# A change to a kernel

A Trainium2 kernel in raw Bass. Each change is traced through the code before it is run; then its result is given, and at the end why.

## The inputs

From the reference program:

~~~python
kernel_name = 'mk_seq_postln_d1_jaxref_r8_e239b9'
~~~

The reference program's inputs, by name, type and shape:

~~~text
L0_attn_x: float32 [4, 1024, 128]
L0_attn_W_attn: float32 [384, 128]
L0_attn_b_attn: float32 [384]
L0_attn_W_proj: float32 [128, 128]
L0_attn_b_proj: float32 [128]
L0_ffn_Wr: float32 [128, 8]
L0_ffn_br: float32 [8]
L0_ffn_W1: float32 [8, 128, 512]
L0_ffn_b1: float32 [8, 512]
L0_ffn_W2: float32 [8, 512, 128]
L0_ffn_b2: float32 [8, 128]
~~~

## The kernel

This version passes the check below. Parts that the changes do not touch are left out, as marked.

~~~python
from contextlib import ExitStack
import concourse.bass as bass
from concourse import mybir
F32 = mybir.dt.float32
BF16 = mybir.dt.bfloat16
U32 = mybir.dt.uint32
I32 = mybir.dt.int32
ALU = mybir.AluOpType
ACT = mybir.ActivationFunctionType
AX = mybir.AxisListType
P = 128
B, T, C = 4, 1024, 128
NH = 16
HD = C // NH
E, H = 8, 512
QUADS = 4
HQ = NH // QUADS
TILES = T // P
N = B * T
NT = N // P
BANK = 512
PARTS = 3
GRP = 32
SHIFT_ROW = PARTS * GRP
SCALE = 1.0 / HD ** 0.5
MASKED = -1.0e30
EPS = 1e-5
STACK_DMAS = 2 * PARTS * PARTS
CHOICES = 2
JR = CHOICES * TILES
BLK = 256
BT = BLK // P
REGION = N + BLK
ROW = C + 2
NBLK = 40
NOWHERE = CHOICES * N
HC = H // P
WROW = H + HC * C + HC + C
ROWS_STEP = 16 * JR
MOST = N // BLK
ROUTE_CONSTS = 11
def max_fills():
    fills = []
    for i in range(TILES):
        keys = P * (i + 1)
        for piece, k0 in enumerate(range(0, keys, BANK)):
            w = min(BANK, keys - k0)
            per_bank = BANK // w if w <= BANK // 2 else 1
            for h0 in range(0, HQ, per_bank):
                fills.append((i, piece, h0, per_bank, k0, w))
    return fills
def exp_groups():
    groups = []
    for c in range(T // BANK):
        for j in range(BANK * (c + 1) // P):
            q0 = max(P * j, BANK * c)
            w = BANK * (c + 1) - q0
            per_bank = BANK // w if w <= BANK // 2 else 1
            groups.append((c, j, q0, w, P * j >= BANK * c, min(per_bank, HQ)))
    return groups
MAX_FILLS = max_fills()
GROUPS = exp_groups()
NMAX = len(MAX_FILLS)
NG = len(GROUPS)
FILLS = [HQ // g[5] for g in GROUPS]
FILL0 = [sum(FILLS[:g]) for g in range(NG)]
NEXP = sum(FILLS)
DIAG = [g for g in range(NG) if GROUPS[g][4]]
NDIAG = len(DIAG)
LAST_OF_CHUNK = [max(g for g in range(NG) if GROUPS[g][0] == c) for c in range(2)]
PT_SLOTS = 4
GATE_GROUP = 3
LAG = 2
RING = 3
AHEAD = 12
assert NMAX == NEXP
def taken_before(u, k):
    return u * NEXP + (k - RING if k >= RING else max(j for j in range(NEXP) if j % RING == k) - NEXP) + 1
def max_fill_beside(b, q, k):
    d, n = (1, k + AHEAD) if k + AHEAD < NMAX else (2, k + AHEAD - NMAX)
    if isinstance(b, int) and b == B - 1 and q + d >= QUADS:
        return None
    return b + (q + d) // QUADS, (q + d) % QUADS, n
SIDE = [
# ... lines 85 to 90 left out
START = ["q0+", "k0+", "q1+", "k1+", "v0+", "v1+", "mt+"]
FLUSH = ["otr1-", "ont0-", "y0-", "ont1-", "y1-", "xt0-", "xt1-", "rl-", "rk-"]
SIDE_N = sum(len(s) for s in SIDE)
def absent(b, q, job):
    if isinstance(b, int) and b == 0:
        return job.endswith("-") and (q == 0 or job == "rk-")
    if isinstance(b, int) and b == B - 1:
        return job.endswith("+") and (job != "mt+" or q == QUADS - 1)
    return False
SIDE_ORDER = ([("start", 0, job) for job in START]
              + [(b, q, job) for b in range(B) for q in range(QUADS) for _, job in SIDE[q] if not absent(b, q, job)]
              + [("flush", 0, job) for job in FLUSH])
def side_at(b, q, job):
    if isinstance(b, int):
        return SIDE_ORDER.index((b, q, job))
    return b * SIDE_N + (SIDE_ORDER.index((1, q, job)) - SIDE_N)
def flush_at(job):
    return SIDE_ORDER.index(("flush", 0, job))
def wait_apart(eng, true_by_now, *waits):
    values = [v if isinstance(v, int) else eng.to_reg(v) for _, v in waits]
    eng.wait_ge(*true_by_now)
    for (sem, _), value in zip(waits, values):
        eng.wait_ge(sem, value)
def own_copy(eng, value):
    if isinstance(value, int):
        return value
    register = eng.alloc_register(f"copy_{eng.engine.name}")
    eng.reg_mov(register, value)
    return eng.snap(register)
def attention(nc, ctx, x, xT, ropeT, wqkvT, bqk, bv_rows, wpT, bp_rows, wr, br_rows, x1_dram, rows_dram, carry, table):
    def sb(name, shape, dt):
        return ctx.enter_context(nc.sbuf_tensor(name, shape, dt))
    def ps(name, shape, dt):
        return ctx.enter_context(nc.psum_tensor(name, shape, dt))
    def sem(name):
        return ctx.enter_context(nc.semaphore(name))
# ... lines 127 to 137 left out
    minus_half = sb("minus_half", [P, TILES], F32)
# ... lines 139 to 150 left out
    shift = sb("shift", [P, PARTS, HQ, TILES], BF16)
# ... lines 152 to 158 left out
    stats = sb("stats", [P, TILES, 6], F32)
    mv = sb("mv", [P, TILES, 2], F32)
    var_e = sb("var_e", [P, TILES], F32)
    rstd = sb("rstd", [P, TILES], F32)
# ... lines 163 to 175 left out
    rows = sb("rows", [P, CHOICES, TILES, ROW], F32)
# ... lines 177 to 230 left out
    ln_step = sem("ln_step")
    var_ready = sem("var_ready")
    rstd_done = sem("rstd_done")
# ... lines 234 to 249 left out
    NCONST = 8
    CONSTS_IN = (const_in, 16 * NCONST)
    CHUNKS = [(c, which) for c in range(T // BANK) for which in range(2)]
    block = ctx.enter_context(nc.Block())
    @block.sync
    def _(sp):
        for dst, src in ((w_qkv, wqkvT), (rope, ropeT), (b_qk, bqk), (b_v, bv_rows), (w_p, wpT), (b_p, bp_rows),
                         (w_r, wr), (b_r, br_rows)):
            if dst is rope:
                sp.dma_start(x_t[:, :], xT[:, 0:T]).then_inc(x_t_in, 16)
            sp.dma_start(dst[:, :], src).then_inc(const_in, 16)
        def stack(b, q):
            first = isinstance(b, int) and b == 0
# ... lines 263 to 269 left out
            for i in range(PARTS):
                for j in range(PARTS):
                    r = GRP * i + HD * j
                    sp.dma_start(q_st[q][r:r + HD, :, :], parts[rows, 0, i, :]).then_inc(stacked[q], 16)
                    sp.dma_start(k_st[q][r:r + HD, :, :], parts[rows, 1, j, :]).then_inc(stacked[q], 16)
        def shift_rows(b, q, at):
            sp.wait_ge(side_free, at + 1)
            sp.dma_start(q_st[q][SHIFT_ROW:SHIFT_ROW + PARTS, :, :], shift_t[:, :]).then_inc(shift_in, 16)
        def store_x1(b, n):
            wait_apart(sp, CONSTS_IN, (x1_ready, n))
            sp.dma_start(x1_dram[bass.ds(b * T, T), :].rearrange("(i p) c -> p i c", p=P), x1[:, :, :])\
              .then_inc(x1_out, 16)
        def load_rows(b):
            waits = [(x1_out, 16 * b + 16)]
            if not (isinstance(b, int) and b == 0):
                waits += [(scattered, ROWS_STEP * b)]
            wait_apart(sp, CONSTS_IN, *waits)
            for r in range(CHOICES):
                sp.dma_start(rows[:, r, :, 0:C], x1_dram[bass.ds(b * T, T), :].rearrange("(i p) c -> p i c", p=P))\
                  .then_inc(rows_in, 16)
        def unit(b, q):
# ... lines 291 to 294 left out
            if q == 1:
                if not absent(b, q, "q0+"):
                    wait_apart(sp, CONSTS_IN, (side_full, side_at(b, 0, "otr0")))
                    sp.dma_start(x_t[:, :], xT[:, bass.ds((b + 1) * T, T)]).then_inc(x_t_in, 16)
                    stack(b + 1, 0)
                if not absent(b, q, "rk-"):
# ... lines 301 to 332 left out
    def vfill_at(b):
        if isinstance(b, int) and b == 0:
            return START.index("v1+")
        return side_at(b - 1, 3, "v1+")
    @block.gpsimd
    def _(pool):
        pool.memset(ident[:, :], 0.0).then_inc(const_set, 1)
        pool.memset(causal[:, :], 0.0).then_inc(const_set, 1)
        pool.memset(minus_half[:, :], -0.5).then_inc(const_set, 1)
        pool.memset(zero[:, :], 0.0).then_inc(const_set, 1)
        pool.wait_ge(const_set, 4)
# ... lines 344 to 349 left out
        def rest_of(b, which, c):
            n = 4 * b + 2 * c + which
            cols = slice(BANK * c, BANK * (c + 1))
            pool.wait_ge(high_part, n + 1)
            pool.tensor_tensor(rest[:, which, cols], qk[:, which, cols], parts[:, which, 0, cols], ALU.subtract)\
                .then_inc(rest_done, 1)
        def low_part(b, which, c):
            n = 4 * b + 2 * c + which
            cols = slice(BANK * c, BANK * (c + 1))
            pool.wait_ge(mid_part, n + 1)
            pool.tensor_tensor(parts[:, which, 2, cols], rest[:, which, cols], parts[:, which, 1, cols],
                               ALU.subtract).then_inc(split, 1)
        def split_shift(u, u_parity):
            old = neg[:, u_parity, 0, :, :]
# ... lines 364 to 366 left out
            wait_apart(pool, CONSTS_IN, *waits)
            pool.tensor_copy(shift[:, 0, :, :], old).then_inc(shift_step, 1)
            pool.wait_ge(shift_step, 3 * u + 1)
            pool.tensor_tensor(neg_r[:, :, :], old, shift[:, 0, :, :], ALU.subtract)\
                .then_inc(shift_step, 1)
            wait_apart(pool, CONSTS_IN, (shift_step, 3 * u + 2))
            pool.tensor_copy(shift[:, 1, :, :], neg_r[:, :, :]).then_inc(shift_step, 1)
            pool.wait_ge(shift_step, 3 * u + 3)
            pool.tensor_tensor(shift[:, 2, :, :], neg_r[:, :, :], shift[:, 1, :, :], ALU.subtract)\
                .then_inc(shift_split, 1)
        def copy_v(b, q, at):
            first = isinstance(b, int) and b == 0
            wait_apart(pool, CONSTS_IN, (side_free, at + 1),
                       (v_aug_set, 2) if first else (pv_done, (4 * b + q - 3) * NG))
            pool.tensor_copy(v_aug[:, q, :, :, 0:HD],
                             v_st[:, :, GRP * q:GRP * (q + 1)].rearrange("p i (h d) -> p i h d", d=HD))\
                .then_inc(v_ready, 1)
        def mask_weights(u, g):
            c, j, q0, w, _, _ = GROUPS[g]
            wait_apart(pool, CONSTS_IN, (exp_done, u * NEXP + FILL0[g] + FILLS[g]))
            view = pt[:, g % PT_SLOTS, :, 0:P]
            pool.affine_select(out=view, in_=view, compare_op=ALU.is_ge, fill=0.0, base=0,
                               pattern=[[0, HQ], [1, P]], channel_multiplier=-1).then_inc(masked, 1)
        def inverse_std(n):
            pool.wait_ge(var_ready, n + 1)
            half = slice(0, TILES)
            pool.tensor_tensor(rstd[:, :], var_e[:, :], minus_half[:, :], ALU.pow).then_inc(rstd_done, 1)
        def scatter(b, columns):
            wait_apart(pool, CONSTS_IN, (row_ready, b + 1), (rows_in, 16 * CHOICES * (b + 1)))
            for j in columns:
                pool.indirect_dma_start(rows_dram[:, :], bass.IndirectOffsetOnAxis(ap=row_i[:, j:j + 1], axis=0),
                                        rows[:, j // TILES, j % TILES, :], None).then_inc(scattered, 16)
        def unit(b, q):
            u = 4 * b + q
# ... lines 401 to 429 left out
        for c, which in CHUNKS:
# ... lines 431 to 437 left out
        pool.iota(iota_e[:, :], pattern=[[1, E]], base=0, channel_multiplier=0,
                  allow_small_or_imprecise_dtypes=True).then_inc(route_const, 1)
        pool.iota(dest[:, :].rearrange("p (r i) -> p r i", r=CHOICES), pattern=[[N, CHOICES], [P, TILES]], base=0,
                  channel_multiplier=1, allow_small_or_imprecise_dtypes=True).then_inc(route_const, 1)
        pool.iota(carry[:, :], pattern=[[REGION, E]], base=0, channel_multiplier=0,
                  allow_small_or_imprecise_dtypes=True).then_inc(route_const, 1)
        pool.memset(ones[:, :], 1.0).then_inc(route_const, 1)
        pool.memset(hot[:, 0, :], 0.0).then_inc(route_const, 1)
        pool.iota(first_row[:, :], pattern=[[REGION, E]], base=0, channel_multiplier=0,
                  allow_small_or_imprecise_dtypes=True).then_inc(route_const, 1)
        pool.iota(steps_m[:, :], pattern=[[BLK, MOST]], base=0, channel_multiplier=0,
                  allow_small_or_imprecise_dtypes=True).then_inc(route_const, 1)
        pool.iota(block_no[:, :], pattern=[[1, NBLK]], base=0, channel_multiplier=0,
                  allow_small_or_imprecise_dtypes=True).then_inc(route_const, 1)
        pool.memset(pad[:, :, :], 0.0).then_inc(route_const, 1)
        pool.wait_ge(route_const, 9)
# ... lines 454 to 467 left out
    def _(act):
        def exps(u, g):
            c, j, q0, w, _, per_bank = GROUPS[g]
            slot = g % PT_SLOTS
            for k in range(FILLS[g]):
                f = u * NEXP + FILL0[g] + k
                if k == 0 and not (isinstance(u, int) and u == 0 and g < PT_SLOTS):
                    act.wait_ge(pv_done, u * NG + g - PT_SLOTS + 1)
                act.wait_ge(exp_full, f + 1)
                act.activation(pt[:, slot, k * per_bank:(k + 1) * per_bank, 0:w],
                               ring_exp[(FILL0[g] + k) % RING][:, 0:per_bank * w].rearrange("p (h w) -> p h w", w=w),
                               ACT.Exp, scale=SCALE).then_inc(exp_done, 1)
        def take_o(u, c):
            act.wait_ge(pv_done, u * NG + LAST_OF_CHUNK[c] + 1)
            act.activation(o_t[:, c, :], o_bank[:, :], ACT.Copy).then_inc(o_taken, 1)
        def copy_out(dst, at):
            act.wait_ge(side_full, at + 1)
            act.activation(dst, side[:, :].rearrange("p (i t) -> p i t", t=P), ACT.Copy).then_inc(side_free, 1)
        def middle_part(b, c, which):
            cols = slice(BANK * c, BANK * (c + 1))
            act.wait_ge(rest_done, 4 * b + 2 * c + which + 1)
            act.activation(parts[:, which, 1, cols], rest[:, which, cols], ACT.Copy).then_inc(mid_part, 1)
        def side_job(job, at):
            if job[:3] == "ont":
                copy_out(on_t[:, :, :], at)
            if job[:2] == "xt":
                half = int(job[2])
                copy_out(x1_t[:, 4 * half:4 * half + 4, :], at)
        def gate_exp(b):
            act.wait_ge(diff_done, b + 1)
            act.activation(ex[:, :], diff[:, :], ACT.Exp).then_inc(ex_done, 1)
        def unit(b, q):
            u = 4 * b + q
            for g in range(NG):
# ... lines 502 to 511 left out
                if q == 1 and 4 <= g < 8 and not absent(b, q, "q0+"):
                    middle_part(b + 1, *CHUNKS[g - 4])
        act.wait_ge(const_set, 4)
        for q in range(1, QUADS):
            for st in (q_st[q][:, :, :], k_st[q][0:SHIFT_ROW, :, :]):
                rows = st.shape[0]
                ins = act.activation(st.rearrange("p h t -> p (h t)").bitcast(F32),
                                     zero[0:rows, :].to_broadcast([rows, HQ * T // 2]), ACT.Copy)
            ins.then_inc(q_clear_act, 1)
            if q == 1:
                for c, which in CHUNKS:
# ... lines 523 to 537 left out
    def _(dve):
        def reduce_fill(b, q, n):
# ... lines 540 to 544 left out
            dve.tensor_reduce(neg[:, q % 2, piece, h0:h0 + heads, i],
                              ring_max[n % RING][:, 0:heads * w].rearrange("p (h w) -> p h w", w=w),
                              AX.X, ALU.max, negate=True).then_inc(max_taken, 1)
            if n == NMAX - 1:
                dve.wait_ge(max_taken, (u + 1) * NMAX)
                late = neg[:, q % 2, 0, :, TILES // 2:]
                dve.tensor_tensor(late, late, neg[:, q % 2, 1, :, TILES // 2:], ALU.min).then_inc(neg_done, 1)
        def side_job(b, q, job, at):
            name = job.rstrip("+-")
            dve.wait_ge(side_full, at + 1)
            if name in ("q0", "q1", "k0", "k1"):
# ... lines 556 to 561 left out
                dve.scalar_tensor_tensor(out=qk[:, which, cols], in0=side[:, :], scalar=b_qk[:, which:which + 1],
                                         in1=rope[:, cols], op0=ALU.add, op1=ALU.mult).then_inc(side_free, 1)
                dve.wait_ge(side_free, at + 1)
                dve.tensor_copy(parts[:, which, 0, cols], qk[:, which, cols]).then_inc(high_part, 1)
            elif name in ("v0", "v1"):
# ... lines 567 to 569 left out
                dve.tensor_tensor(v_st[:, 4 * c:4 * c + 4, :], side[:, :].rearrange("p (i c) -> p i c", c=C),
                                  b_v[:, :].unsqueeze(1).to_broadcast([P, 4, C]), ALU.add).then_inc(side_free, 1)
            elif name == "mt":
                u = 4 * b + q
# ... lines 574 to 585 left out
            elif name in ("y0", "y1"):
# ... lines 587 to 590 left out
                dve.tensor_tensor(res[:, tiles, :], side[:, :].rearrange("p (i c) -> p i c", c=C),
                                  x_res[:, tiles, :], ALU.add).then_inc(side_free, 1)
                dve.wait_ge(side_free, at + 1)
                for i in range(4):
                    dve.bn_stats(stats[:, 4 * half + i, :], res[:, 4 * half + i, :]).then_inc(ln_step, 1)
                wait_apart(dve, CONSTS_IN, (ln_step, step + 4))
                for i in range(4):
                    dve.bn_aggr(mv[:, 4 * half + i, :], stats[:, 4 * half + i, :]).then_inc(ln_step, 1)
                if half == 1:
                    dve.wait_ge(ln_step, step + 8)
                    dve.tensor_scalar(var_e[:, :], mv[:, :, 1], EPS, None, ALU.add).then_inc(var_ready, 1)
        def normalise(b, half):
            if half == 0:
                dve.wait_ge(rstd_done, b + 1)
                if not (isinstance(b, int) and b == 0):
                    dve.wait_ge(x1_out, 16 * b)
            for i in range(4 * half, 4 * half + 4):
                ins = dve.tensor_scalar(x1[:, i, :], res[:, i, :], mv[:, i, 0:1], rstd[:, i:i + 1],
                                        ALU.subtract, ALU.mult)
            ins.then_inc(x1_ready, 1)
        def take_logits(b, at):
            dve.wait_ge(side_full, at + 1)
            dve.tensor_tensor(logits[:, :, :],
                              side[:, 0:TILES * E].rearrange("p (i e) -> p i e", e=E),
                              b_r[:, :].unsqueeze(1).to_broadcast([P, TILES, E]), ALU.add).then_inc(side_free, 1)
        def top_two(b):
            dve.wait_ge(route_const, ROUTE_CONSTS)
            dve.wait_ge(side_free, (side_at(b + 1, 0, "rl-") if not (isinstance(b, int) and b == B - 1)
                                    else flush_at("rl-")) + 1)
            for i in range(TILES):
                dve.max(top[:, i, :], logits[:, i, :]).then_inc(top_step, 1)
            dve.wait_ge(top_step, 2 * TILES * b + TILES)
            dve.tensor_tensor(diff[:, :], top[:, :, 1], top[:, :, 0], ALU.subtract).then_inc(diff_done, 1)
        def one_hots(b):
            for i in range(TILES):
                dve.max_index(topi[:, i, :], top[:, i, :], logits[:, i, :]).then_inc(top_step, 1)
            dve.wait_ge(top_step, 2 * TILES * (b + 1))
            dve.tensor_copy(topf[:, :].rearrange("p (r i) -> p i r", r=CHOICES), topi[:, :, 0:CHOICES])\
               .then_inc(gate_step, 1)
            dve.wait_ge(gate_step, 5 * b + 1)
            dve.tensor_tensor(hot[:, 1:, :], topf[:, :].unsqueeze(2).to_broadcast([P, JR, E]),
                              iota_e[:, :].unsqueeze(1).to_broadcast([P, JR, E]), ALU.is_equal).then_inc(hot_done, 1)
        def gates(b):
            dve.wait_ge(ex_done, b + 1)
            dve.tensor_scalar(den[:, :], ex[:, :], 1.0, None, ALU.add).then_inc(gate_step, 1)
            if not (isinstance(b, int) and b == 0):
                dve.wait_ge(scattered, ROWS_STEP * b)
                dve.wait_ge(dest_step, b)
            dve.wait_ge(gate_step, 5 * b + 2)
            dve.reciprocal(rows[:, 0, :, C], den[:, :]).then_inc(gate_step, 1)
            dve.wait_ge(gate_step, 5 * b + 3)
            dve.tensor_tensor(rows[:, 1, :, C], rows[:, 0, :, C], ex[:, :], ALU.mult).then_inc(gate_step, 1)
            dve.tensor_copy(rows[:, :, :, C + 1], dest[:, :].rearrange("p (r i) -> p r i", r=CHOICES))\
               .then_inc(gate_step, 1)
        def row_numbers(b, at):
            dve.wait_ge(side_full, at + 1)
            dve.tensor_tensor(place[:, :, :], side[:, 0:JR * E].rearrange("p (j e) -> p j e", e=E),
                              carry[:, :].unsqueeze(1).to_broadcast([P, JR, E]), ALU.add).then_inc(place_step, 1)
            dve.wait_ge(place_step, 3 * b + 1)
            dve.tensor_tensor(carry[:, :], carry[:, :], side[:, JR * E:(JR + 1) * E], ALU.add).then_inc(side_free, 1)
            dve.tensor_tensor(place[:, :, :], place[:, :, :], hot[:, 1:, :], ALU.mult).then_inc(place_step, 1)
            dve.wait_ge(place_step, 3 * b + 2)
            dve.tensor_reduce(row_f[:, :], place[:, :, :], AX.X, ALU.add).then_inc(place_step, 1)
            dve.wait_ge(gate_step, 5 * b + 5)
            dve.tensor_scalar(dest[:, :], dest[:, :], float(T), None, ALU.add).then_inc(dest_step, 1)
            dve.wait_ge(place_step, 3 * b + 3)
            dve.tensor_copy(row_i[:, :], row_f[:, :]).then_inc(row_ready, 1)
        def block_tables():
            dve.wait_ge(side_free, len(SIDE_ORDER))
            dve.tensor_tensor(count[:, :], carry[:, :], first_row[:, :], ALU.subtract).then_inc(tab_step, 1)
            dve.tensor_copy(carry_i[:, :], carry[:, :]).then_inc(carry_done, 1)
            dve.wait_ge(tab_step, 1)
            dve.tensor_tensor(over[:, :, :], count[:, :].unsqueeze(2).to_broadcast([P, E, MOST]),
                              steps_m[:, :].unsqueeze(1).to_broadcast([P, E, MOST]), ALU.is_gt).then_inc(tab_step, 1)
            dve.wait_ge(tab_step, 2)
            dve.tensor_reduce(blocks[:, :], over[:, :, :], AX.X, ALU.add).then_inc(tab_step, 1)
            dve.wait_ge(tab_step, 3)
            dve.tensor_copy(ends[:, 0, :], blocks[:, :]).then_inc(tab_step, 1)
            at = 4
            for n in range(3):
                src, dst, by = n % 2, 1 - n % 2, 1 << n
                dve.wait_ge(tab_step, at)
                dve.tensor_copy(ends[:, dst, 0:by], ends[:, src, 0:by]).then_inc(tab_step, 1)
                dve.tensor_tensor(ends[:, dst, by:], ends[:, src, by:], ends[:, src, :E - by], ALU.add)\
                   .then_inc(tab_step, 1)
# ... lines 676 to 681 left out
            dve.tensor_tensor(past_end[:, :, :], past[:, :, :], ends[:, 1, :].unsqueeze(1).to_broadcast(blocks_shape),
                              ALU.mult).then_inc(tab_step, 1)
            dve.tensor_reduce(expert_f[:, :], past[:, :, :], AX.X, ALU.add).then_inc(tab_step, 1)
            dve.wait_ge(tab_step, at + 3)
            dve.tensor_reduce(start_f[:, :], past_end[:, :, :], AX.X, ALU.max).then_inc(tab_step, 1)
            dve.tensor_scalar(used[:, :], expert_f[:, :], float(E), float(BLK), ALU.is_lt, ALU.mult).then_inc(tab_step, 1)
            dve.tensor_scalar(table[:, 0, :], expert_f[:, :], float(E - 1), float(P), ALU.min, ALU.mult)\
               .then_inc(tab_step, 1)
            dve.wait_ge(tab_step, at + 6)
            dve.tensor_tensor(nth[:, :], block_no[:, :], start_f[:, :], ALU.subtract).then_inc(tab_step, 1)
            dve.wait_ge(tab_step, at + 7)
            dve.tensor_tensor(nth[:, :], nth[:, :], used[:, :], ALU.mult).then_inc(tab_step, 1)
            dve.tensor_scalar(row0_f[:, :], expert_f[:, :], float(REGION), None, ALU.mult).then_inc(tab_step, 1)
            dve.wait_ge(tab_step, at + 9)
            dve.tensor_tensor(table[:, 1, :], row0_f[:, :], nth[:, :], ALU.add).then_inc(tab_step, 1)
        def run_side(b, q, job, at):
            if job == "rk-":
# ... lines 699 to 773 left out
        def fill_exp(u, q, g, k):
            c, j, q0, w, _, per_bank = GROUPS[g]
            s = FILL0[g] + k
            if s == 0:
                pe.wait_ge(shift_in, 16 * (u + 1))
            if not (isinstance(u, int) and u == 0 and s < RING):
                pe.wait_ge(exp_done, taken_before(u, s))
            for h in range(per_bank):
                last = pe.matmul(ring_exp[s % RING][:, h * w:(h + 1) * w],
                                 k_st[q][0:SHIFT_ROW + PARTS, k * per_bank + h, P * j:P * (j + 1)],
                                 q_st[q][0:SHIFT_ROW + PARTS, k * per_bank + h, q0:q0 + w], start=True, stop=True)
            last.then_inc(exp_full, 1)
# ... lines 786 to 878 left out
        pe.wait_ge(const_set, 7)
        for job in START[:-1]:
            side_job(0, 0, job, START.index(job))
        for n in range(NMAX):
            fill_max(0, 0, n)
        for n in range(AHEAD):
            fill_max(0, 1, n)
        side_job(0, 0, "mt+", START.index("mt+"))
        for q in range(QUADS):
            unit(0, q, 0)
        with pe.Fori(1, B - 1) as b:
            b_max = own_copy(pe, b)
            for q in range(QUADS):
                unit(b, q, b_max)
        for q in range(QUADS):
            unit(B - 1, q, B - 1)
        for g in range(NG - LAG, NG):
            values(4 * B - 1, 3, g)
        for job in FLUSH:
            run_side(B, 0, job, flush_at(job))
def experts(nc, ctx, x1_dram, rows_dram, y_dram, table, w_all, out):
    def sb(name, shape, dt):
        return ctx.enter_context(nc.sbuf_tensor(name, shape, dt))
    def ps(name, shape, dt):
        return ctx.enter_context(nc.psum_tensor(name, shape, dt))
    def sem(name):
        return ctx.enter_context(nc.semaphore(name))
    SLOTS = 8
    CT = BANK // P
    NC = NT // CT
    ident = sb("ident2", [P, P], F32)
    w = sb("w", [P, SLOTS, WROW], F32)
    xin = sb("xin", [P, SLOTS, BT, ROW], F32)
    dest_i = sb("dest_i", [P, SLOTS, BT], U32)
    xt = sb("xt", [P, 2, BLK], F32)
    hid = sb("hid", [P, 2, HC, BLK], F32)
    y_sum = sb("y_sum", [P, 2, BT, C], F32)
    y_gated = sb("y_gated", [P, SLOTS, BT, C], F32)
    x_fin = sb("x_fin", [P, 2, CT, C], F32)
    y_fin = sb("y_fin", [P, 2, CHOICES, CT, C], F32)
    acc = sb("acc", [P, 2, CT, C], F32)
    stats = sb("stats2", [P, CT, 6], F32)
    mv = sb("mv2", [P, CT, 2], F32)
    var_e = sb("var_e2", [P, CT], F32)
    rstd = sb("rstd2", [P, CT], F32)
    minus_half = sb("minus_half2", [P, CT], F32)
    y_out = sb("y_out", [P, 2, CT, C], F32)
    hp = [ps(f"hp{i}", [P, BANK], F32) for i in range(4)]
    yp = [ps(f"yp{i}", [P, BANK], F32) for i in range(2)]
    tp = [ps(f"tp{i}", [P, BANK], F32) for i in range(2)]
    const_set = sem("const_set2")
    w_in = [sem(f"w_in{s}") for s in range(SLOTS)]
    rows_in = [sem(f"block_in{s}") for s in range(SLOTS)]
    x_turned = sem("x_turned")
    xt_done = sem("xt_done")
    hp_full = sem("hp_full")
    hid_done = sem("hid_done")
    yp_full = sem("yp_full")
    y_summed = sem("y_summed")
    dest_done = sem("dest_done")
    y_ready = sem("y_ready")
    y_written = [sem(f"y_written{s}") for s in range(SLOTS)]
    fin_in = [sem(f"fin_in{s}") for s in range(2)]
    acc_step = sem("acc_step")
    ln_step = sem("ln_step2")
    var_ready = sem("var_ready2")
    rstd_done = sem("rstd_done2")
    out_ready = sem("out_ready")
    out_stored = sem("out_stored")
    block = ctx.enter_context(nc.Block())
    @block.sync
    def _(sp):
        def load(i, s):
            wrow = sp.value_load(table[0:1, 0, bass.ds(i, 1)], min_val=0, max_val=P * (E - 1))
            sp.dma_start(w[:, s, :], w_all[bass.ds(wrow, P), :]).then_inc(w_in[s], 16)
            row = sp.value_load(table[0:1, 1, bass.ds(i, 1)], min_val=0, max_val=REGION * E)
            sp.dma_start(xin[:, s, :, :], rows_dram[bass.ds(row, BLK), :].rearrange("(j p) c -> p j c", p=P))\
              .then_inc(rows_in[s], 16)
        for s in range(SLOTS):
            load(s, s)
        with sp.Fori(1, NBLK // SLOTS) as g:
            for s in range(SLOTS):
                sp.wait_ge(y_ready, SLOTS * (g - 1) + s + 1)
                load(SLOTS * g + s, s)
        def load_fin(c, slot):
            src = bass.ds(c * BANK, BANK)
            sp.dma_start(x_fin[:, slot, :, :], x1_dram[src, :].rearrange("(i p) c -> p i c", p=P))\
              .then_inc(fin_in[slot], 16)
            for r in range(CHOICES):
                sp.dma_start(y_fin[:, slot, r, :, :],
                             y_dram[bass.ds(c * BANK + r * N, BANK), :].rearrange("(i p) c -> p i c", p=P))\
                  .then_inc(fin_in[slot], 16)
        for s in range(SLOTS):
            sp.wait_ge(y_written[s], 16 * BT * (NBLK // SLOTS))
        load_fin(0, 0)
        load_fin(1, 1)
        def store(c, s):
            sp.wait_ge(out_ready, c + 1)
            sp.dma_start(out[bass.ds(c * BANK, BANK), :].rearrange("(i p) c -> p i c", p=P), y_out[:, s, :, :])\
              .then_inc(out_stored, 16)
        with sp.Fori(0, NC // 2 - 1) as c2:
            for s in range(2):
                c = 2 * c2 + s
                store(c, s)
                load_fin(c + 2, s)
        for s in range(2):
            store(NC - 2 + s, s)
        sp.wait_ge(out_stored, 16 * NC)
    @block.gpsimd
    def _(pool):
        pool.memset(minus_half[:, :], -0.5).then_inc(const_set, 1)
        pool.memset(ident[:, :], 0.0).then_inc(const_set, 1)
        pool.wait_ge(const_set, 2)
        pool.affine_select(out=ident[:, :], in_=ident[:, :], compare_op=ALU.not_equal, fill=1.0, base=0,
                           pattern=[[-1, P]], channel_multiplier=1).then_inc(const_set, 1)
        with pool.Fori(0, NBLK // SLOTS) as g:
            for s in range(SLOTS):
                wait_apart(pool, (const_set, 3), (y_ready, SLOTS * g + s + 1))
                for j in range(BT):
                    pool.indirect_dma_start(y_dram[:, :], bass.IndirectOffsetOnAxis(ap=dest_i[:, s, j:j + 1], axis=0),
                                            y_gated[:, s, j, :], None,
                                            bounds_check=NOWHERE - 1, oob_is_err=False).then_inc(y_written[s], 16)
        with pool.Fori(0, NC) as c:
            pool.wait_ge(var_ready, c + 1)
            pool.tensor_tensor(rstd[:, :], var_e[:, :], minus_half[:, :], ALU.pow).then_inc(rstd_done, 1)
    @block.scalar
    def _(act):
        def take_x(i, s):
            act.wait_ge(x_turned, i + 1)
            act.activation(xt[:, s % 2, :], tp[s % 2][:, 0:BLK], ACT.Copy).then_inc(xt_done, 1)
        def take_hidden(i, s):
            for k in range(HC):
                if k % 2 == 0:
                    act.wait_ge(hp_full, 2 * i + k // 2 + 1)
                act.activation(hid[:, s % 2, k, :], hp[2 * (s % 2) + k // 2][:, BLK * (k % 2):BLK * (k % 2 + 1)],
                               ACT.Relu, bias=w[:, s, H + HC * C + k:H + HC * C + k + 1]).then_inc(hid_done, 1)
        take_x(0, 0)
        with act.Fori(0, NBLK // SLOTS - 1) as g:
            for s in range(SLOTS):
                i = SLOTS * g + s
                take_x(i + 1, s + 1)
                take_hidden(i, s)
        for s in range(SLOTS):
            i = NBLK - SLOTS + s
            if s < SLOTS - 1:
                take_x(i + 1, s + 1)
            take_hidden(i, s)
    @block.vector
    def _(dve):
        dve.wait_ge(const_set, 3)
        def finish(g, i, s):
            if not (isinstance(g, int) and g == 0):
                dve.wait_ge(y_written[s], 16 * BT * g)
            dve.wait_ge(rows_in[s], 16 * (g + 1))
            dve.tensor_copy(dest_i[:, s, :], xin[:, s, :, C + 1]).then_inc(dest_done, 1)
            dve.wait_ge(yp_full, i + 1)
            dve.tensor_tensor(y_sum[:, s % 2, :, :], yp[s % 2][:, 0:BT * C].rearrange("p (j c) -> p j c", c=C),
                              w[:, s, H + HC * C + HC:].unsqueeze(1).to_broadcast([P, BT, C]), ALU.add)\
               .then_inc(y_summed, 1)
            dve.wait_ge(y_summed, i + 1)
            dve.wait_ge(dest_done, i + 1)
            dve.tensor_tensor(y_gated[:, s, :, :], y_sum[:, s % 2, :, :],
                              xin[:, s, :, C:C + 1].to_broadcast([P, BT, C]), ALU.mult).then_inc(y_ready, 1)
        for s in range(SLOTS):
            finish(0, s, s)
        with dve.Fori(1, NBLK // SLOTS) as g:
            for s in range(SLOTS):
                finish(g, SLOTS * g + s, s)
        def chunk(c2, c, s):
            dve.wait_ge(fin_in[s], 16 * (1 + CHOICES) * (c2 + 1))
            dve.tensor_tensor(acc[:, s, :, :], x_fin[:, s, :, :], y_fin[:, s, 0, :, :], ALU.add).then_inc(acc_step, 1)
            dve.wait_ge(acc_step, 2 * c + 1)
            dve.tensor_tensor(acc[:, s, :, :], acc[:, s, :, :], y_fin[:, s, 1, :, :], ALU.add).then_inc(acc_step, 1)
            dve.wait_ge(acc_step, 2 * c + 2)
            for k in range(CT):
                dve.bn_stats(stats[:, k, :], acc[:, s, k, :]).then_inc(ln_step, 1)
            wait_apart(dve, (const_set, 3), (ln_step, 8 * c + 4))
            for k in range(CT):
                dve.bn_aggr(mv[:, k, :], stats[:, k, :]).then_inc(ln_step, 1)
            dve.wait_ge(ln_step, 8 * c + 8)
            dve.tensor_scalar(var_e[:, :], mv[:, :, 1], EPS, None, ALU.add).then_inc(var_ready, 1)
            dve.wait_ge(rstd_done, c + 1)
            if not (isinstance(c2, int) and c2 == 0):
                dve.wait_ge(out_stored, 16 * (c - 1))
            for k in range(CT):
                ins = dve.tensor_scalar(y_out[:, s, k, :], acc[:, s, k, :], mv[:, k, 0:1], rstd[:, k:k + 1],
                                        ALU.subtract, ALU.mult)
            ins.then_inc(out_ready, 1)
        for s in range(2):
            chunk(0, s, s)
        with dve.Fori(1, NC // 2) as c2:
            for s in range(2):
                chunk(c2, 2 * c2 + s, s)
    @block.tensor
    def _(pe):
        def turn(g, i, s):
            pe.wait_ge(rows_in[s], 16 * (g + 1))
            for j in range(BT):
                ins = pe.transpose(tp[s % 2][:, P * j:P * (j + 1)], xin[:, s, j, 0:C], ident[:, :])
            ins.then_inc(x_turned, 1)
        def up(g, i, s):
            pe.wait_ge(w_in[s], 16 * (g + 1))
            pe.wait_ge(xt_done, i + 1)
            if not (isinstance(i, int) and i < 2):
                pe.wait_ge(hid_done, HC * (i - 1))
            for k in range(HC):
                ins = pe.matmul(hp[2 * (s % 2) + k // 2][:, BLK * (k % 2):BLK * (k % 2 + 1)],
                                w[:, s, P * k:P * (k + 1)], xt[:, s % 2, :], start=True, stop=True)
                if k % 2:
                    ins.then_inc(hp_full, 1)
        def down(i, s):
            pe.wait_ge(hid_done, HC * (i + 1))
            if not (isinstance(i, int) and i < 2):
                pe.wait_ge(y_summed, i - 1)
            for j in range(BT):
                for k in range(HC):
                    ins = pe.matmul(yp[s % 2][:, C * j:C * (j + 1)], hid[:, s % 2, k, P * j:P * (j + 1)],
                                    w[:, s, H + C * k:H + C * (k + 1)], start=k == 0, stop=k == HC - 1)
            ins.then_inc(yp_full, 1)
        def step(g, s):
            i = SLOTS * g + s
            if s < SLOTS - 1:
                turn(g, i + 1, s + 1)
            elif not (isinstance(g, int) and g == NBLK // SLOTS - 1):
                turn(g + 1, i + 1, 0)
            up(g, i, s)
            if not (isinstance(i, int) and i == 0):
                down(i - 1, (s - 1) % SLOTS)
        pe.wait_ge(const_set, 3)
        turn(0, 0, 0)
        for s in range(SLOTS):
            step(0, s)
        with pe.Fori(1, NBLK // SLOTS - 1) as g:
            for s in range(SLOTS):
                step(g, s)
        for s in range(SLOTS):
            step(NBLK // SLOTS - 1, s)
        down(NBLK - 1, SLOTS - 1)
def program(nc, x, xT, ropeT, wqkvT, bqk, bv_rows, wpT, bp_rows, wr, br_rows, w_all, out):
    x1_dram = nc.dram_tensor("x1_dram", (N, C), F32, kind="Internal").ap()
    rows_dram = nc.dram_tensor("rows_dram", (REGION * E + BLK, ROW), F32, kind="Internal").ap()
    y_dram = nc.dram_tensor("y_dram", (CHOICES * N, C), F32, kind="Internal").ap()
    with ExitStack() as outer:
        carry = outer.enter_context(nc.sbuf_tensor("carry", [P, E], F32))
        table = outer.enter_context(nc.sbuf_tensor("table", [P, 2, NBLK], I32))
        with ExitStack() as ctx:
            attention(nc, ctx, x, xT, ropeT, wqkvT, bqk, bv_rows, wpT, bp_rows, wr, br_rows, x1_dram, rows_dram,
                      carry, table)
        with ExitStack() as ctx:
            experts(nc, ctx, x1_dram, rows_dram, y_dram, table, w_all, out)
def rope_rows():
    import numpy as np
    theta = (np.float32(1.0) / np.float32(10000.0) ** (
        np.float32(2.0) * np.arange(0, HD // 2, dtype=np.float32) / np.float32(HD))).astype(np.float32)
    ang = np.arange(1, T + 1, dtype=np.float32)[None, :] * theta[:, None]
    f = (np.cos(ang) + np.sin(ang)).astype(np.float32)
    f = np.concatenate([f, f], axis=0)
    return np.tile(np.repeat(f, HQ, axis=0), (QUADS, 1))
def kernel(**inputs):
    import numpy as np
    import concourse.bacc as bacc
    from concourse.bass_utils import run_bass_kernel_spmd
    a = {k: np.asarray(v) for k, v in inputs.items()}
    x = a["L0_attn_x"].reshape(N, C)
    def by_channel(w):
        return w.reshape(QUADS, HQ, HD, -1).transpose(0, 2, 1, 3).reshape(C, -1)
    wq, wk, wv = a["L0_attn_W_attn"].reshape(3, C, C)
    bq, bk, bv = a["L0_attn_b_attn"].reshape(3, C)
# ... lines 1147 to 1166 left out
    args = [nc.dram_tensor(f"in_{k}", v.shape, F32, kind="ExternalInput").ap() for k, v in arrays.items()]
    out = nc.dram_tensor("out_0", (N, C), F32, kind="ExternalOutput").ap()
# ... lines 1169 to 1172 left out
~~~

## The check

Each version is built for the chip and then run in the instruction-level simulator with its race detector on. The run must end, and the outputs must be finite and agree with the reference within bounds. A version can fail by a data race, a semaphore race, a deadlock, NaN or inf, wrong values, a read of memory that it has not written, or a refusal by the build. The simulator fills memory that was never written with NaN and refuses most reads of bytes that still belong to an earlier tile.

## Change 1, to the kernel above

~~~diff
--- before.py
+++ after.py
@@ -32,7 +32,7 @@
 BT = BLK // P
 REGION = N + BLK
 ROW = C + 2
-NBLK = 40
+NBLK = (CHOICES * N + E * (BLK - 1)) // BLK
 NOWHERE = CHOICES * N
 HC = H // P
 WROW = H + HC * C + HC + C
@@ -906,6 +906,8 @@
     SLOTS = 8
     CT = BANK // P
     NC = NT // CT
+    GROUPS_OF_BLOCKS = NBLK // SLOTS
+    LAST = NBLK % SLOTS
     ident = sb("ident2", [P, P], F32)
     w = sb("w", [P, SLOTS, WROW], F32)
     xin = sb("xin", [P, SLOTS, BT, ROW], F32)
@@ -914,13 +916,15 @@
     hid = sb("hid", [P, 2, HC, BLK], F32)
     y_sum = sb("y_sum", [P, 2, BT, C], F32)
     y_gated = sb("y_gated", [P, SLOTS, BT, C], F32)
-    x_fin = sb("x_fin", [P, 2, CT, C], F32)
-    y_fin = sb("y_fin", [P, 2, CHOICES, CT, C], F32)
+    x_fin = sb("x_fin", [P, NT, C], F32)
+    y_fin = sb("y_fin", [P, CHOICES, NT, C], F32)
+    y_pair = sb("y_pair", [P, 2, CT, C], F32)
     acc = sb("acc", [P, 2, CT, C], F32)
     stats = sb("stats2", [P, CT, 6], F32)
-    mv = sb("mv2", [P, CT, 2], F32)
-    var_e = sb("var_e2", [P, CT], F32)
-    rstd = sb("rstd2", [P, CT], F32)
+    mv = sb("mv2", [P, 2, CT, 2], F32)
+    var_e = sb("var_e2", [P, 2, CT], F32)
+    rstd = sb("rstd2", [P, 2, CT], F32)
+    shift = sb("shift2", [P, 2, CT], F32)
     minus_half = sb("minus_half2", [P, CT], F32)
     y_out = sb("y_out", [P, 2, CT, C], F32)
     hp = [ps(f"hp{i}", [P, BANK], F32) for i in range(4)]
@@ -938,14 +942,24 @@
     dest_done = sem("dest_done")
     y_ready = sem("y_ready")
     y_written = [sem(f"y_written{s}") for s in range(SLOTS)]
-    fin_in = [sem(f"fin_in{s}") for s in range(2)]
-    acc_step = sem("acc_step")
+    x_in = sem("x_in")
+    y_in = [sem(f"y_in{c}") for c in range(NC)]
+    pair_done = sem("pair_done")
+    acc_done = sem("acc_done")
     ln_step = sem("ln_step2")
     var_ready = sem("var_ready2")
     rstd_done = sem("rstd_done2")
+    shift_done = sem("shift_done")
     out_ready = sem("out_ready")
     out_stored = sem("out_stored")
     block = ctx.enter_context(nc.Block())
+    def load_results(eng, r):
+        for s in range(SLOTS):
+            eng.wait_ge(y_written[s], 16 * BT * (GROUPS_OF_BLOCKS + (s < LAST)))
+        for c in range(NC):
+            rows = slice(N * r + BANK * c, N * r + BANK * (c + 1))
+            eng.dma_start(y_fin[:, r, CT * c:CT * (c + 1), :], y_dram[rows, :].rearrange("(i p) c -> p i c", p=P))\
+               .then_inc(y_in[c], 16)
     @block.sync
     def _(sp):
         def load(i, s):
@@ -956,33 +970,21 @@
               .then_inc(rows_in[s], 16)
         for s in range(SLOTS):
             load(s, s)
-        with sp.Fori(1, NBLK // SLOTS) as g:
-            for s in range(SLOTS):
+        def refill(g, slots):
+            for s in range(slots):
                 sp.wait_ge(y_ready, SLOTS * (g - 1) + s + 1)
                 load(SLOTS * g + s, s)
-        def load_fin(c, slot):
-            src = bass.ds(c * BANK, BANK)
-            sp.dma_start(x_fin[:, slot, :, :], x1_dram[src, :].rearrange("(i p) c -> p i c", p=P))\
-              .then_inc(fin_in[slot], 16)
-            for r in range(CHOICES):
-                sp.dma_start(y_fin[:, slot, r, :, :],
-                             y_dram[bass.ds(c * BANK + r * N, BANK), :].rearrange("(i p) c -> p i c", p=P))\
-                  .then_inc(fin_in[slot], 16)
-        for s in range(SLOTS):
-            sp.wait_ge(y_written[s], 16 * BT * (NBLK // SLOTS))
-        load_fin(0, 0)
-        load_fin(1, 1)
-        def store(c, s):
-            sp.wait_ge(out_ready, c + 1)
-            sp.dma_start(out[bass.ds(c * BANK, BANK), :].rearrange("(i p) c -> p i c", p=P), y_out[:, s, :, :])\
-              .then_inc(out_stored, 16)
-        with sp.Fori(0, NC // 2 - 1) as c2:
+        with sp.Fori(1, GROUPS_OF_BLOCKS) as g:
+            refill(g, SLOTS)
+        refill(GROUPS_OF_BLOCKS, LAST)
+        sp.dma_start(x_fin[:, :, :], x1_dram.rearrange("(i p) c -> p i c", p=P)).then_inc(x_in, 16)
+        load_results(sp, 0)
+        with sp.Fori(0, NC // 2) as c2:
             for s in range(2):
                 c = 2 * c2 + s
-                store(c, s)
-                load_fin(c + 2, s)
-        for s in range(2):
-            store(NC - 2 + s, s)
+                sp.wait_ge(out_ready, CT * (c + 1))
+                sp.dma_start(out[bass.ds(c * BANK, BANK), :].rearrange("(i p) c -> p i c", p=P), y_out[:, s, :, :])\
+                  .then_inc(out_stored, 16)
         sp.wait_ge(out_stored, 16 * NC)
     @block.gpsimd
     def _(pool):
@@ -991,16 +993,31 @@
         pool.wait_ge(const_set, 2)
         pool.affine_select(out=ident[:, :], in_=ident[:, :], compare_op=ALU.not_equal, fill=1.0, base=0,
                            pattern=[[-1, P]], channel_multiplier=1).then_inc(const_set, 1)
-        with pool.Fori(0, NBLK // SLOTS) as g:
-            for s in range(SLOTS):
+        def scatter(g, slots):
+            for s in range(slots):
                 wait_apart(pool, (const_set, 3), (y_ready, SLOTS * g + s + 1))
                 for j in range(BT):
                     pool.indirect_dma_start(y_dram[:, :], bass.IndirectOffsetOnAxis(ap=dest_i[:, s, j:j + 1], axis=0),
                                             y_gated[:, s, j, :], None,
                                             bounds_check=NOWHERE - 1, oob_is_err=False).then_inc(y_written[s], 16)
-        with pool.Fori(0, NC) as c:
+        with pool.Fori(0, GROUPS_OF_BLOCKS) as g:
+            scatter(g, SLOTS)
+        scatter(GROUPS_OF_BLOCKS, LAST)
+        def chunk(c, s):
+            pool.wait_ge(y_in[c], 16 * CHOICES)
+            if c >= 2:
+                pool.wait_ge(acc_done, c - 1)
+            tiles = slice(CT * c, CT * (c + 1))
+            pool.tensor_tensor(y_pair[:, s, :, :], y_fin[:, 0, tiles, :], y_fin[:, 1, tiles, :], ALU.add)\
+                .then_inc(pair_done, 1)
+        def inverse_std(c, s):
             pool.wait_ge(var_ready, c + 1)
-            pool.tensor_tensor(rstd[:, :], var_e[:, :], minus_half[:, :], ALU.pow).then_inc(rstd_done, 1)
+            pool.tensor_tensor(rstd[:, s, :], var_e[:, s, :], minus_half[:, :], ALU.pow).then_inc(rstd_done, 1)
+        for c in range(NC):
+            chunk(c, c % 2)
+            if c >= 1:
+                inverse_std(c - 1, (c - 1) % 2)
+        inverse_std(NC - 1, (NC - 1) % 2)
     @block.scalar
     def _(act):
         def take_x(i, s):
@@ -1013,16 +1030,29 @@
                 act.activation(hid[:, s % 2, k, :], hp[2 * (s % 2) + k // 2][:, BLK * (k % 2):BLK * (k % 2 + 1)],
                                ACT.Relu, bias=w[:, s, H + HC * C + k:H + HC * C + k + 1]).then_inc(hid_done, 1)
         take_x(0, 0)
-        with act.Fori(0, NBLK // SLOTS - 1) as g:
-            for s in range(SLOTS):
+        def group(g, slots, more):
+            for s in range(slots):
                 i = SLOTS * g + s
-                take_x(i + 1, s + 1)
+                if more or s < slots - 1:
+                    take_x(i + 1, s + 1)
                 take_hidden(i, s)
-        for s in range(SLOTS):
-            i = NBLK - SLOTS + s
-            if s < SLOTS - 1:
-                take_x(i + 1, s + 1)
-            take_hidden(i, s)
+        with act.Fori(0, GROUPS_OF_BLOCKS) as g:
+            group(g, SLOTS, True)
+        group(GROUPS_OF_BLOCKS, LAST, False)
+        load_results(act, 1)
+        def normalise(c2, s):
+            c = 2 * c2 + s
+            act.wait_ge(shift_done, c + 1)
+            if not (isinstance(c2, int) and c2 == 0):
+                act.wait_ge(out_stored, 16 * (c - 1))
+            for k in range(CT):
+                act.activation(y_out[:, s, k, :], acc[:, s, k, :], ACT.Identity, bias=shift[:, s, k:k + 1],
+                               scale=rstd[:, s, k:k + 1]).then_inc(out_ready, 1)
+        for s in range(2):
+            normalise(0, s)
+        with act.Fori(1, NC // 2) as c2:
+            for s in range(2):
+                normalise(c2, s)
     @block.vector
     def _(dve):
         dve.wait_ge(const_set, 3)
@@ -1041,34 +1071,39 @@
                               xin[:, s, :, C:C + 1].to_broadcast([P, BT, C]), ALU.mult).then_inc(y_ready, 1)
         for s in range(SLOTS):
             finish(0, s, s)
-        with dve.Fori(1, NBLK // SLOTS) as g:
+        with dve.Fori(1, GROUPS_OF_BLOCKS) as g:
             for s in range(SLOTS):
                 finish(g, SLOTS * g + s, s)
-        def chunk(c2, c, s):
-            dve.wait_ge(fin_in[s], 16 * (1 + CHOICES) * (c2 + 1))
-            dve.tensor_tensor(acc[:, s, :, :], x_fin[:, s, :, :], y_fin[:, s, 0, :, :], ALU.add).then_inc(acc_step, 1)
-            dve.wait_ge(acc_step, 2 * c + 1)
-            dve.tensor_tensor(acc[:, s, :, :], acc[:, s, :, :], y_fin[:, s, 1, :, :], ALU.add).then_inc(acc_step, 1)
-            dve.wait_ge(acc_step, 2 * c + 2)
+        for s in range(LAST):
+            finish(GROUPS_OF_BLOCKS, SLOTS * GROUPS_OF_BLOCKS + s, s)
+        def statistics(c, s):
+            dve.wait_ge(pair_done, c + 1)
+            if not (isinstance(c, int) and c < 2):
+                dve.wait_ge(out_ready, CT * (c - 1))
+            dve.tensor_tensor(acc[:, s, :, :], y_pair[:, s, :, :], x_fin[:, bass.ds(CT * c, CT), :], ALU.add)\
+               .then_inc(acc_done, 1)
+            dve.wait_ge(acc_done, c + 1)
             for k in range(CT):
                 dve.bn_stats(stats[:, k, :], acc[:, s, k, :]).then_inc(ln_step, 1)
             wait_apart(dve, (const_set, 3), (ln_step, 8 * c + 4))
             for k in range(CT):
-                dve.bn_aggr(mv[:, k, :], stats[:, k, :]).then_inc(ln_step, 1)
+                dve.bn_aggr(mv[:, s, k, :], stats[:, k, :]).then_inc(ln_step, 1)
             dve.wait_ge(ln_step, 8 * c + 8)
-            dve.tensor_scalar(var_e[:, :], mv[:, :, 1], EPS, None, ALU.add).then_inc(var_ready, 1)
+            dve.tensor_scalar(var_e[:, s, :], mv[:, s, :, 1], EPS, None, ALU.add).then_inc(var_ready, 1)
+        def shifts(c, s):
             dve.wait_ge(rstd_done, c + 1)
-            if not (isinstance(c2, int) and c2 == 0):
-                dve.wait_ge(out_stored, 16 * (c - 1))
-            for k in range(CT):
-                ins = dve.tensor_scalar(y_out[:, s, k, :], acc[:, s, k, :], mv[:, k, 0:1], rstd[:, k:k + 1],
-                                        ALU.subtract, ALU.mult)
-            ins.then_inc(out_ready, 1)
-        for s in range(2):
-            chunk(0, s, s)
+            dve.scalar_tensor_tensor(out=shift[:, s, :], in0=mv[:, s, :, 0], scalar=-1.0, in1=rstd[:, s, :],
+                                     op0=ALU.mult, op1=ALU.mult).then_inc(shift_done, 1)
+        dve.wait_ge(x_in, 16)
+        statistics(0, 0)
+        statistics(1, 1)
+        shifts(0, 0)
         with dve.Fori(1, NC // 2) as c2:
-            for s in range(2):
-                chunk(c2, 2 * c2 + s, s)
+            statistics(2 * c2, 0)
+            shifts(2 * c2 - 1, 1)
+            statistics(2 * c2 + 1, 1)
+            shifts(2 * c2, 0)
+        shifts(NC - 1, 1)
     @block.tensor
     def _(pe):
         def turn(g, i, s):
@@ -1095,12 +1130,10 @@
                     ins = pe.matmul(yp[s % 2][:, C * j:C * (j + 1)], hid[:, s % 2, k, P * j:P * (j + 1)],
                                     w[:, s, H + C * k:H + C * (k + 1)], start=k == 0, stop=k == HC - 1)
             ins.then_inc(yp_full, 1)
-        def step(g, s):
+        def step(g, s, more=True):
             i = SLOTS * g + s
-            if s < SLOTS - 1:
-                turn(g, i + 1, s + 1)
-            elif not (isinstance(g, int) and g == NBLK // SLOTS - 1):
-                turn(g + 1, i + 1, 0)
+            if more:
+                turn(g + (s + 1) // SLOTS, i + 1, (s + 1) % SLOTS)
             up(g, i, s)
             if not (isinstance(i, int) and i == 0):
                 down(i - 1, (s - 1) % SLOTS)
@@ -1108,12 +1141,12 @@
         turn(0, 0, 0)
         for s in range(SLOTS):
             step(0, s)
-        with pe.Fori(1, NBLK // SLOTS - 1) as g:
+        with pe.Fori(1, GROUPS_OF_BLOCKS) as g:
             for s in range(SLOTS):
                 step(g, s)
-        for s in range(SLOTS):
-            step(NBLK // SLOTS - 1, s)
-        down(NBLK - 1, SLOTS - 1)
+        for s in range(LAST):
+            step(GROUPS_OF_BLOCKS, s, s < LAST - 1)
+        down(NBLK - 1, LAST - 1)
 def program(nc, x, xT, ropeT, wqkvT, bqk, bv_rows, wpT, bp_rows, wr, br_rows, w_all, out):
     x1_dram = nc.dram_tensor("x1_dram", (N, C), F32, kind="Internal").ap()
     rows_dram = nc.dram_tensor("rows_dram", (REGION * E + BLK, ROW), F32, kind="Internal").ap()
~~~

### Trace

1. The diff in order.
 - `NBLK` becomes a formula, which resizes `table` and the block loops. `GROUPS_OF_BLOCKS` and `LAST` are new.
 - SBUF: `x_fin` and `y_fin` hold all tokens; `y_pair` and `shift2` are new; `mv`, `var_e`, `rstd` get two slots.
 - Semaphores: `fin_in` and `acc_step` go; `x_in`, `y_in[c]`, `pair_done`, `acc_done`, `shift_done` come.
 - `load_results` is run by SP (r=0) and ACT (r=1).
 - SP: `refill`, one `x_fin` load, a plain store loop.
 - Pool: `scatter` with a tail, `chunk`, `inverse_std`.
 - ACT: `group` with a tail, `normalise`.
 - DVE: a `finish` tail, `statistics`, `shifts`.
 - PE: `step(..., more)`, tail steps, `down(NBLK - 1, LAST - 1)`.

2. Block count. (2·4096 + 8·255)//256 = 10232//256 = 39. So there are 4 whole groups and `LAST` = 7. Are 39 blocks enough? The sum of ceil(n_e/256) over 8 experts with total 8192 is at most floor(10232/256) = 39, so no used block is lost. An unused block takes `expert_f` = 8 and row 8·REGION, and `rows_dram` has BLK rows from there. The largest table index is 38, inside [P, 2, 39]. The middle of `block_tables` and the padding writes are left out; the printed shapes follow `NBLK`.

3. Space. Per partition: w 36992, xin 8320, x_fin 16384, y_fin 32768, hid 8192, y_gated 8192, y_pair, acc and y_out 4096 each, xt and y_sum 2048 each, plus small tiles. That is about 128 KB, far below the roughly 208 KiB usable. PSUM is unchanged. The semaphore growth is under a dozen.

4. SP loads. `Fori(1, 4)` refills groups 1 to 3; `refill(4, 7)` loads blocks 32..38 after `y_ready` 25..31. Block 32 in slot 0 overwrites block 24, whose DVE `y_gated` was increment 25; that result follows `yp_full`, hence PE and ACT use of `w` and `xin`. Slots 0..6 finish with `rows_in` and `w_in` at 80, slot 7 at 64.

5. PE. In the loop at g=3, s=7, `turn(3 + 1, 32, 0)` waits `rows_in[0]` ≥ 80, matching the fifth load. That load needs `y_ready` 25, from `down(24)`, issued at step 25, earlier than step 31: no cycle. Tail: s=0..5 turn blocks 33..38, s=6 turns none, and `down(38, 6)` closes. Slot parity holds as 8g+s has the parity of s. Does turn(i+1) overwrite a live `tp`? `up(i-1)` already waited `xt_done` ≥ i, so `take_x(i-1)` has finished.

6. ACT blocks. `take_x(0,0)`, then 32 iterations take x 1..32, then the tail takes 33..38: 39 in total, against 39 turns. Hidden runs 0..38, and `hid_done` reaches 156, which `down(38)` awaits. At s=7 the argument s+1 = 8 is used only modulo 2.

7. DVE and Pool blocks. The tail `finish(4, 32 + s, s)` waits `y_written[s]` ≥ 16·2·4 = 128: exactly four earlier groups of two DMAs, with the fifth not yet issuable. Pool scatters 39 blocks. `load_results` waits 160 for s<7 and 128 for s=7; these are full totals on both SP and ACT, so all of `y_dram` has landed before either reads it.

8. Is `y_in[c]`, incremented from two queues, ambiguous? SP and ACT each add 16 and Pool waits 32, the whole count. The Trainium skill's page on DMA says only the full count means landed; here the full count of both is needed. `x_in` has one DMA and one wait at 16. `x1_dram` was complete for SP: `load_rows(3)` needs `x1_out` ≥ 64. Its call is in left-out lines, but those lines are untouched.

9. WAR on `y_pair`. Pool chunk c≥2 waits `acc_done` ≥ c-1, meaning statistics(c-2) has read that slot. RAW: DVE waits `pair_done` ≥ c+1.

10. WAR on `acc`. `statistics(2)` waits `out_ready` ≥ 4, all four activations of chunk 0; `statistics(7)` waits 24, chunks 0..5. The DVE's own readers of chunk c-2 finished before their shift released ACT. `acc_done` ≥ c+1 guards the bn_stats reads.

11. Single-buffered `stats`: statistics(c) starts bn_stats after the DVE has waited `ln_step` ≥ 8(c-1)+8, so the old bn_aggr reads are over. Each chunk adds 8, and the waits 8c+4 and 8c+8 are exact.

12. Can Pool overwrite `rstd[s]` while ACT still scales with it? `inverse_std(c)` waits `var_ready` ≥ c+1, incremented after `statistics(c)` waited `out_ready` ≥ 4(c-1), after normalise(c-2). Closed transitively; `shift` is covered by the same wait, as shifts(c) follows statistics(c). `mv[s]` and `var_e[s]` were consumed through shifts(c-2) and `inverse_std(c-2)`, both before `out_ready` 4(c-1).

13. ACT's reads in `normalise`: `shift_done` ≥ c+1 follows the DVE wait on `rstd_done` ≥ c+1 and on `acc_done`. The value is rstd·acc - mean·rstd, with `shift` = (mean·-1)·rstd, the same normalisation. The Trainium skill's ScalarE page allows per-partition scale and bias pointers and lists identity among the cheap filler functions of every set. All engines' new operands sit in SBUF at partition 0; the two-input DVE operations thus start in one quadrant.

14. Deadlock trial of the tail. Pool: chunk0, chunk1, inv0, chunk2 (acc 1), inv1, chunk3 (acc 2), inv2. DVE: stat0, stat1, shift0 (rstd 1), stat2 (pair 3, out 4), shift1 (rstd 2), stat3 (pair 4, out 8), shift2. ACT: norm0 after shift 1, norm1 after shift 2, norm2 after shift 3 and `out_stored` 16. stat2 needs chunk2 and norm0, neither needing stat2; stat3 needs chunk3 (acc 2, already met) and norm1 (shift1, already issued). The last trip c2=3 does stat6, shift5, stat7, shift6, then shift7 with inv7. `pair_done`, `acc_done`, `var_ready`, `rstd_done` and `shift_done` end at 8; `out_ready` ends at 32 and SP waits up to 32.

15. `y_out` reuse. `out_stored` ≥ 16(c-1) with store c-1 possibly also in flight shares one semaphore between two DMAs. The Trainium skill warns that completion is not FIFO per queue, so on silicon partial counts could mix. For the check, the removed DVE wait had the identical threshold, with store(c-1) equally issuable then; both stores still come from SP. The pattern is carried over rather than created, leaving residual risk.

16. Dynamic forms: `x_fin[:, bass.ds(CT * c, CT), :]` reaches tiles 28..31 at c=7, in bounds. Register-valued waits back to back already occur in `finish`. Whether the builder objects to a register offset on a DVE operand is not shown by the printed lines.

17. Weighing: every new buffer has a writer and a counted wait. The riskiest new access is ACT's read of `rstd[:, s, k:k+1]` against Pool's rewrite, closed by `dve.wait_ge(out_ready, CT * (c - 1))` ahead of `var_ready`. The shared `out_stored` count and the dynamic DVE operand remain as small doubts. The forecast is that it passes.

Verdict before the run: it passes the check (chance of passing: 85 in 100).

### Result

The version failed with a semaphore race.

~~~text
SemaphoreRace: Activation (I-10933) waits for semaphore $200 out_stored >= 16, which can be met by SP (I-10488) (incremented it to 16) and also by SP (I-10500) (incremented it to 32): on hardware the wait may pass after either.
~~~

## Trying a fix

Step 15 found this. At c = 2, Activation (I-10933) waits for `out_stored` at 16; SP's stores I-10488 and I-10500 both feed it, and neither finish is ordered. The repair counts each `y_out` slot apart, which keeps both stores in flight.

~~~diff
--- before.py
+++ after.py
@@ -952,5 +952,5 @@
     shift_done = sem("shift_done")
     out_ready = sem("out_ready")
-    out_stored = sem("out_stored")
+    out_stored = [sem(f"out_stored{s}") for s in range(2)]
     block = ctx.enter_context(nc.Block())
     def load_results(eng, r):
@@ -985,6 +985,7 @@
                 sp.wait_ge(out_ready, CT * (c + 1))
                 sp.dma_start(out[bass.ds(c * BANK, BANK), :].rearrange("(i p) c -> p i c", p=P), y_out[:, s, :, :])\
-                  .then_inc(out_stored, 16)
-        sp.wait_ge(out_stored, 16 * NC)
+                  .then_inc(out_stored[s], 16)
+        for s in range(2):
+            sp.wait_ge(out_stored[s], 16 * (NC // 2))
     @block.gpsimd
     def _(pool):
@@ -1045,5 +1046,5 @@
             act.wait_ge(shift_done, c + 1)
             if not (isinstance(c2, int) and c2 == 0):
-                act.wait_ge(out_stored, 16 * (c - 1))
+                act.wait_ge(out_stored[s], 16 * c2)
             for k in range(CT):
                 act.activation(y_out[:, s, k, :], acc[:, s, k, :], ACT.Identity, bias=shift[:, s, k:k + 1],
~~~

Before chunk c = 2·c2 + s, slot s has had exactly c2 stores, so 16·c2 is its full count. The next store into that slot needs `out_ready` from activations behind this wait, so its increment cannot count early. Both totals end at 64, which SP awaits. One semaphore is added, and the waits make no new cycle. The other new semaphores are compute counts or whole DMA counts; a fault hidden behind the first message is the remaining risk. Chance of passing: 88 in 100.

The patched version passed the check.

The run confirms that one `out_stored` per `y_out` slot ends the race and that the check finds no second fault behind it, though the patched version was not run on a chip. It cures the fault: each wait takes the full count of its own slot. It costs one semaphore and gives up no overlap and no part of the change.

## Why change 1 failed

By the checker's rule, an increment that a wait does not count but that can stand in for one it counts must be ordered after the wait or after the increments counted. The Trainium skill's DMA page gives the reason: sixteen SDMA engines each post +1, so one engine's two can stand in for another's missing one, and ACT may overwrite a slot still being read. A chip could store wrong rows (not run). Before the change, the `fin_in` wait protected these lines.

The trace in hindsight. Step 15 reached the place and the page's warning, then closed it with "the removed DVE wait had the identical threshold" and "carried over rather than created". It compared thresholds and did not list what stood before the old wait. The old `chunk` began with `dve.wait_ge(fin_in[s], 16 * (1 + CHOICES) * (c2 + 1))`. For c = 2 that is 96, which includes `load_fin(2, 0)`, issued by SP after `store(0, 0)`. Both span 128 partitions, so all 16 engines. By the DMA page an engine's semaphore write lands after its earlier writes, so 96 implies store 0 had landed and 16 was already reached. This is likely also what satisfied the checker.

The change issues all the loads ahead of the stores and deletes `load_fin`, so this order vanishes. Step 14 took "`out_stored` 16" as met without asking which store meets it. Step 17 then named ACT's read of `rstd` the riskiest access and left the shared `out_stored` count as a small doubt; the ranking was wrong, though the guard it names for `rstd` holds. The counts recomputed in steps 2, 3, 5 and 6 hold.

To carry over. When a change removes or hoists loads interleaved with stores on one queue, check whether a wait on those loads was what proved an earlier store complete. If it was, and the later store's increment is now ordered neither after the wait nor after the first store's increments, a wait for the first one's count on a shared semaphore is ambiguous.
